# A change to a kernel

A Trainium2 kernel in raw Bass. Each change is traced through the code before it is run; then its result is given, and at the end why.

## The inputs

From the reference program:

~~~python
kernel_name = 'mk_gnn_resnorm_d1_gnn_r8_120e50'
_drawn_inputs = setup_inputs
def setup_inputs(seed: int=0):
    np.random.seed(seed)
    _w = jnp.asarray
    def _rec_inputs():
        import jax
        import jax.numpy as jnp
        _gk = jax.random.key(seed)
        x = -0.000202 + 1 * jax.random.normal(jax.random.fold_in(_gk, 1), (6250, 128), jnp.float32)
        src = jax.random.randint(jax.random.fold_in(_gk, 2), (100000,), 0, 6250, jnp.int32)
        dst = jnp.minimum((6250 * jax.random.uniform(jax.random.fold_in(_gk, 3), (100000,)) ** 2.0).astype(jnp.int32), 49999)
        _o = jnp.argsort(dst, stable=True)
        src = src[_o]
        dst = dst[_o]
        edge_attr_128 = -8.16379e-05 + 0.999858 * jax.random.normal(jax.random.fold_in(_gk, 12), (100000, 128), jnp.float32)
        return (x, src, dst, edge_attr_128)
    x, src, dst, edge_attr_128 = _rec_inputs()
    def _L0_gnn_setup():
        import jax, jax.numpy as jnp
        import numpy as np
        N, E, D = (6250, 100000, 128)
        SLOPE = 0.2
        key = jax.random.key(seed)
        ks = jax.random.split(key, 8)
        x = jax.random.normal(ks[0], (N, D), dtype=jnp.float32)
        alpha = jax.random.normal(ks[1], (E, D), dtype=jnp.float32)
        Wl = jax.random.normal(ks[2], (D, D), dtype=jnp.float32) / np.sqrt(D).astype(np.float32)
        bl = jax.random.normal(ks[3], (D,), dtype=jnp.float32) * 0.01
        Wr = jax.random.normal(ks[4], (D, D), dtype=jnp.float32) / np.sqrt(D).astype(np.float32)
        br = jax.random.normal(ks[5], (D,), dtype=jnp.float32) * 0.01
        src = jax.random.randint(ks[6], (E,), 0, N, dtype=jnp.int64)
        dst = jax.random.randint(ks[7], (E,), 0, N, dtype=jnp.int64)
        return {'x': x, 'alpha': alpha, 'Wl': Wl, 'bl': bl, 'Wr': Wr, 'br': br, 'src': src, 'dst': dst}
    _L0_gnn_all = _L0_gnn_setup()
    _L0_gnn_in = {k: v for k, v in _L0_gnn_all.items() if k in ('Wl', 'bl', 'Wr', 'br')}
    del _L0_gnn_all
    return {'x': x, 'src': src, 'dst': dst, 'edge_attr_128': edge_attr_128, 'L0_gnn_Wl': _L0_gnn_in['Wl'], 'L0_gnn_bl': _L0_gnn_in['bl'], 'L0_gnn_Wr': _L0_gnn_in['Wr'], 'L0_gnn_br': _L0_gnn_in['br']}
def setup_inputs(seed=0):
    import zlib
    import numpy as np
    out = dict(_drawn_inputs(seed))
    spreads = {}
    factors = {'L0_gnn_bl': 8.0, 'L0_gnn_br': 8.0}
    for name, (base, spread) in spreads.items():
        noise = np.random.default_rng([zlib.crc32(name.encode()), seed]).standard_normal(out[name].shape)
        drawn = base * np.exp(spread * noise) if base else spread * noise
        out[name] = jnp.asarray(drawn.astype(out[name].dtype))
    for name, factor in factors.items():
        out[name] = (out[name] * factor).astype(out[name].dtype)
    return out
~~~

## The kernel

This version passes the check below. Parts that the changes do not touch are left out, as marked.

~~~python
def build_gnn_layer(nc, x, src, dst, edge_attr, w_left, b_left, w_right, b_right, out):
    from contextlib import ExitStack
    import concourse.bass as bass
    from concourse import mybir
    f32, i32, bf16 = mybir.dt.float32, mybir.dt.int32, mybir.dt.bfloat16
    ALU = mybir.AluOpType
    ACT = mybir.ActivationFunctionType
    EngineType = mybir.EngineType
    P = 128
    N, D = x.shape
    E = src.shape[0]
    BLOCKS = -(-N // P)
    ROWS_LAST = N - (BLOCKS - 1) * P
    WIDE = 4
    CHUNKS = -(-E // (8 * P)) * 8
    SHORT = CHUNKS * P - E
    CR, SR = CHUNKS // 8, SHORT // 8
    SPLIT = SHORT * (P - 1)
    PAIRS = CHUNKS + BLOCKS - 1
# ... lines 20 to 32 stand in the diff
    TINY = 1.0e-15
    FAR = 16384.0
    CW = 2 * P + 1
# ... lines 36 to 41 stand in the diff
    READY = [(CH * (c + 1) + CHUNKS - 2) // WIDE for c in range(CH)]
    assert D == P and SHORT % 8 == 0 and PAIRS % 8 == 0 and BLOCKS % CH == 0
    assert CR <= P and PR <= P and ROWS_LAST < P and SPLIT + (CHUNKS - SHORT) * P == E
    rows_dram = nc.dram_tensor("gather_rows", [N, ROW], f32, kind="Internal").ap()
    chunk_dram = nc.dram_tensor("chunk_rows", [CHUNKS, CW], i32, kind="Internal").ap()
    line_dram = nc.dram_tensor("step_lines", [STEPS, 5 * GE], bf16, kind="Internal").ap()
    ctx = ExitStack()
    with ctx:
        def sb(name, shape, dt=f32):
            return ctx.enter_context(nc.sbuf_tensor(name, shape, dt))
        def pb(name, shape=(P, 512), dt=f32):
# ... lines 53 to 67 stand in the diff
        nodeT = sb("nodeT", [P, P], bf16)
# ... lines 69 to 75 stand in the diff
        z = sb("z", [P, GE])
        gap = sb("gap", [P, 2])
        factor = sb("factor", [P, 2])
        had = sb("had", [P, 2, 1])
        ex = sb("ex", [P, 2, 2, WIDE, D])
        step_t = sb("step_t", [P, STEPS * 4], i32)
# ... lines 82 to 108 stand in the diff
        step_f = sb("step_f", [PR, 4, 2, 4])
        step_i = sb("step_i", [PR, 4, 2, 4], i32)
        stats = sb("stats", [P, CH, 6])
        mv = sb("mv", [P, 2, CH, 2])
        logs = sb("logs", [P, 2, CH])
# ... lines 114 to 120 stand in the diff
        iota_i = xg_f[:, 0:PAIRS].bitcast(i32)
# ... lines 122 to 132 stand in the diff
        halves = lambda a: a.rearrange("p (s j) e -> p s (j e)", s=2)
        y = attr_f[:, 0:2 * CH * D].rearrange("p (c b d) -> p c b d", c=2, b=CH)
# ... lines 135 to 141 left out
        ps_left = [ps_sT, ps_u[0]]
        ps_right = [ps_u[1][:, :], ps_q[:, :], ps_w[:, 0, :], ps_w[:, 1, :]]
        ps_wT = ps_q
        ps_count = ps_w
        ps_col = ps_w[:, 1, 400:408]
# ... lines 147 to 160 stand in the diff
        line_in = [sem(f"line_in{i}") for i in range(LINES)]
        edge_in = [sem(f"edge_in{i}") for i in range(EDGES)]
        rows_in = [sem(f"rows_in{i}") for i in range(SLOTS)]
        q_ps = sem("q_ps"); qT_ps = sem("qT_ps"); oh_ok = sem("oh_ok"); ohT_ok = sem("ohT_ok")
        u_ps = sem("u_ps"); v_ok = sem("v_ok"); s_ok = sem("s_ok"); sT_ps = sem("sT_ps")
        F_ok = sem("F_ok"); B_ok = sem("B_ok"); z_ok = sem("z_ok"); gap_ok = sem("gap_ok"); fixed = sem("fixed"); had_ok = sem("had_ok")
# ... lines 167 to 173 stand in the diff
              .rearrange("p (b d) -> p b d", b=CH) for c in range(CH)]
        SURE = "the tables are counted on the chip from dst, whose values are nodes"
        def regs(engine, at, tops):
            loaded = nc.values_load_multi_w_load_instructions(
                at, engines=[engine], min_val=0, max_val=max(tops), skip_runtime_bounds_check_because=SURE)[1]
            return [nc.s_assert_within(a, min_val=0, max_val=b, skip_runtime_bounds_check_because=SURE)
                    for a, b in zip(loaded, tops)]
        LAST = (SPARE, BLOCKS * P, P, BLOCKS * P)
        def has(k):
            return 0 <= k < STEPS
        block = ctx.enter_context(nc.Block())
# ... lines 185 to 191 stand in the diff
                b0, b1 = c * CH, min((c + 1) * CH, BLOCKS - 1)
                if c == CH - 1:
                    sp.wait_ge(c_set, 1)
                    sp.dma_start(x_all[0:ROWS_LAST, BLOCKS - 1, :], x[(BLOCKS - 1) * P:N, :])\
# ... lines 196 to 221 stand in the diff
                if k >= ATTRS:
                    sp.wait_ge(v_ok, k - ATTRS + 1)
                for i in range(WIDE):
                    sp.dma_start(attr[:, k % ATTRS, i, :], edge_attr[bass.ds(first[i], P), :])\
# ... lines 226 to 255 left out
            for c in range(CH):
                b0, b1 = c * CH, min((c + 1) * CH, BLOCKS - 1)
                sp.wait_ge(msg_ok, STEPS - SLOTS + 1 + c)
                if c == CH - 1:
                    sp.dma_start(xf[c][0:ROWS_LAST, CH - 1, :], x[(BLOCKS - 1) * P:N, :]).then_inc(xf_in[c], 16)
                sp.dma_start(xf[c][:, 0:b1 - b0, :],
                             x[b0 * P:b1 * P, :].rearrange("(b p) d -> p b d", p=P)).then_inc(xf_in[c], 16)
# ... lines 263 to 268 stand in the diff
                sp.dma_start(out[b0 * P:b1 * P, :].rearrange("(b p) d -> p b d", p=P),
                             y[:, c % 2, 0:b1 - b0, :]).then_inc(out_s[c % 2], 16)
            sp.wait_ge(out_s[0], 16 * 5)
            sp.wait_ge(out_s[1], 16 * 3)
        @block.gpsimd
        def _(pool):
# ... lines 275 to 287 left out
            G = nc.gpsimd
# ... lines 289 to 295 left out
            for j, source in ((1, n2), (2, iota_n)):
                after(G.tensor_scalar(n_part[:, :], source[:, :], ident[:, j:j + 1], None, ALU.mult))
                after(G.tensor_tensor(total[:, :], total[:, :], n_part[:, :], ALU.add))
# ... lines 299 to 305 stand in the diff
                pool.indirect_dma_start(
                    out=pair_i[:, t, :], out_offset=None, in_=chunk_dram,
# ... lines 308 to 314 stand in the diff
                if k == 5:
                    pool.wait_ge(lines_out, 16)
# ... lines 317 to 320 left out
                for i in range(WIDE):
                    pool.indirect_dma_start(
# ... lines 323 to 334 stand in the diff
            pe.wait_ge(c_set, 1)
            pe.wait_ge(w_in_s, 32)
            for h in range(2):
                nc.tensor.transpose(ps_wT[:, h * D:(h + 1) * D], w_in[:, h, :], ident[:, :]).then_inc(wT_ps, 1)
            def flip(q):
# ... lines 340 to 344 left out
                for b in blocks:
                    last = nc.tensor.transpose(ps_x[q % 2][:, (b % QUAD) * P:(b % QUAD + 1) * P],
                                               x_all[:, b, :], ident[:, :])
                last.then_inc(xT_ps, 1)
            def left(q):
                pe.wait_ge(xT_sb, q + 1)
                if q >= 2:
# ... lines 352 to 376 stand in the diff
                last.then_inc(t_ps, 1)
            flip(0)
            flip(1)
            pe.wait_ge(wT_sb, 1)
            for q in range(QUADS):
# ... lines 382 to 384 left out
                if q in (1, 2):
                    for j in range(0, 4) if q == 1 else range(4, 8):
                        pe.wait_ge(hits_ok, j + 1)
                        for t in range(8):
                            last = nc.tensor.matmul(ps_col[0:PR, t:t + 1], hits[:, j, t * PR:(t + 1) * PR], ones_b[0:CR, 0:1],
                                                    start=(j == 0 and t == 0), stop=(j == 7), skip_group_check=True)
# ... lines 391 to 407 stand in the diff
            pe.wait_ge(c_set, 2)
            def opening(c):
                pe.wait_ge(xf_in[c], 16 + 16 * (c == CH - 1))
                if c == 0:
                    pe.wait_ge(v_ok, STEPS)
                if c == 1:
                    pe.wait_ge(z_ok, STEPS)
                    pe.wait_ge(oh_ok, STEPS)
                if c == 2:
                    pe.wait_ge(msg_ok, STEPS)
                if c == 3:
# ... lines 419 to 426 stand in the diff
                    at, place = numbers[0:4], numbers[4:8]
                if has(k + 1):
# ... lines 429 to 431 left out
                    for i in range(WIDE):
                        last = nc.tensor.transpose(ps_sT[:, i * P:(i + 1) * P], s[:, (k + 1) % 2, i, :], ident[:, :])
                    last.then_inc(sT_ps, 1)
                if has(k + 4):
# ... lines 436 to 441 left out
                    nc.tensor.matmul(ps_q[:, :], nodeT[:, :], edge[:, j, :], start=True, stop=True).then_inc(qT_ps, 1)
                if has(k + 3):
                    u, j = ps_u[(k + 3) % 2], (k + 3) % SLOTS
# ... lines 445 to 458 stand in the diff
                    if k >= 1:
                        pe.wait_ge(msg_ok, k)
                    for i in range(WIDE):
                        last = nc.tensor.transpose(ps_z[:, i * D:(i + 1) * D], z[:, i * P:(i + 1) * P], ident[:, :])
                    last.then_inc(z_ps, 1)
                if has(k + 1):
# ... lines 465 to 468 left out
                    for i in range(WIDE):
                        last = nc.tensor.matmul(ps_q[:, i * P:(i + 1) * P], edge[:, j, i * P:(i + 1) * P], node[:, :],
                                                start=(i == 0), stop=(i == WIDE - 1), skip_group_check=True)
# ... lines 472 to 478 stand in the diff
                        pe.wait_ge(kept, k - 1)
                    for c in range(2):
                        for i in range(WIDE):
                            columns = ps_w[:, c, 0:P] if i == 0 else ps_w[:, c, bass.ds(place[i], P)]
# ... lines 483 to 502 stand in the diff
                act.dma_start(dst_rows[r0:r1, :, 0:P - 1], bass.AP(dst.tensor, 8 * r0 * (P - 1) - 1,
                                                                  [[8 * (P - 1), r1 - r0], [P - 1, 8], [1, P - 1]]))\
                    .then_inc(p_in, 16)
# ... lines 506 to 514 left out
            def turned(q):
                n = min(QUAD, BLOCKS - q * QUAD)
                act.wait_ge(xT_ps, q + 1)
# ... lines 518 to 567 stand in the diff
                    act.wait_ge(qT_ps, k + 5)
# ... lines 569 to 572 left out
                if has(k - 2):
                    new, at = left_over[k - 2]
                    act.wait_ge(rest_ok, k - 1)
                    nc.scalar.activation(acc[:, :, bass.ds(new, P)], ps_w[:, :, bass.ds(at, P)], ACT.Copy).then_inc(kept, 1)
                if has(k):
# ... lines 578 to 585 left out
                    nc.scalar.activation(gap[:, k % 2:k % 2 + 1], B[:, (k - 1) % 3, GE - 1:GE], ACT.Relu,
                                         bias=B[:, k % 3, 0:1], scale=-1.0).then_inc(gap_ok, 1)
# ... lines 588 to 633 left out
            for c in range(CH):
                act.wait_ge(var_ok, c + 1)
                if c >= 2:
                    act.wait_ge(shift_ok, c - 1)
                nc.scalar.activation(logs[:, c % 2, :], mv[:, c % 2, :, 1], ACT.Ln, bias=eps[:, 0:1]).then_inc(logs_ok, 1)
# ... lines 639 to 650 stand in the diff
        @block.vector
        def _(dve):
            n_dv = [0]
            def chained(ins):
                n_dv[0] += 1
                ins.then_inc(dv, 1)
                dve.wait_ge(dv, n_dv[0])
# ... lines 658 to 664 left out
            V.memset(line[:, :, GE:GE + 2], 0.0).then_inc(const_ok, 1)
            dve.wait_ge(const_ok, 1)
            dve.wait_ge(c_iota, 2)
# ... lines 668 to 716 stand in the diff
            V.tensor_copy(chunk_at[:, :], chunk).then_inc(at_ok, 1)
            V.tensor_tensor(row(5), eight_f[0:PR, :], chunk, ALU.subtract)
            V.tensor_scalar(row(6), chunk, float(SHORT), None, ALU.min)
# ... lines 720 to 722 left out
            V.scalar_tensor_tensor(out=step_f[:, 0, :, :], in0=two(chunk), scalar=float(P), in1=two(row(6)),
                                   op0=ALU.mult, op1=ALU.subtract)
            V.tensor_copy(step_f[:, 1, :, :], two(row(5)))
# ... lines 726 to 735 stand in the diff
            V.memset(B[:, 2, GE - 1:GE], -BIG).then_inc(edge_ok, 1)
            dve.wait_ge(pair_in, 128)
            V.tensor_copy(src_f, pair_i[:, :, 0:P]).then_inc(srcf_ok, 1)
# ... lines 739 to 765 left out
            V.tensor_tensor(sq, halves(rel2), halves(rel2), ALU.mult).then_inc(sq_ok, 1)
# ... lines 767 to 772 stand in the diff
                dve.wait_ge(rows_out[q], 16)
            V.memset(acc[:, :, SPARE:SPARE + 4], 0.0).then_inc(spare_ok, 1)
            dve.wait_ge(spare_ok, 1)
            def body(k):
# ... lines 777 to 804 left out
                if has(k + 2):
# ... lines 806 to 810 left out
                    V.tensor_tensor(v[:, :], ps_u[(k + 2) % 2][:, :], attr[:, j, :, :].rearrange("p i d -> p (i d)"),
                                    ALU.mult).then_inc(v_ok, 1)
            for k in range(-2, STEPS + 1):
# ... lines 814 to 836 stand in the diff
                    dve.wait_ge(var_ok, c)
# ... lines 838 to 845 stand in the diff
                if c >= 2:
                    dve.wait_ge(logs_ok, c - 1)
                    dve.wait_ge(shift_ok, c - 1)
# ... lines 849 to 855 stand in the diff
    import concourse.bacc as bacc
# ... lines 857 to 868 left out
~~~

## The check

Each version is built for the chip and then run in the instruction-level simulator with its race detector on. The run must end, and the outputs must be finite and agree with the reference within bounds. A version can fail by a data race, a semaphore race, a deadlock, NaN or inf, wrong values, a read of memory that it has not written, or a refusal by the build. The simulator fills memory that was never written with NaN and refuses most reads of bytes that still belong to an earlier tile.

## Change 1, to the kernel above

~~~diff
--- before.py
+++ after.py
@@ -20,13 +20,12 @@
     STEPS = PAIRS // WIDE
     PR = PAIRS // 8
     GE = WIDE * P
-    ROW = D + 3 * D // 2
+    ROW = 2 * D
     SLOTS = 8
     ATTRS = 5
     LINES = 5
     EDGES = 8
     FIRST = 6
-    RING = 6
     BIG = 1.0e38
     SLOPE = 0.2
     EPS = 1.0e-5
@@ -36,6 +35,8 @@
     CH = 7
     QUAD = 4
     EARLY = 5
+    SHARED = 8
+    MOST = 5
     QUADS = -(-BLOCKS // QUAD)
     ACC = (BLOCKS + WIDE - 1) * P
     SPARE = ACC
@@ -53,15 +54,13 @@
             return ctx.enter_context(nc.psum_tensor(name, list(shape), dt))
         def sem(name):
             return ctx.enter_context(nc.semaphore(name))
-        right = sb("right", [P, BLOCKS, D])
-        recip = right[:, :, :].rearrange("p b d -> p (b d)")
-        xT_all = right[:, :, :]
+        right = sb("right", [P, BLOCKS, 3, D], bf16)
+        right_f = right[:, :, :, :].rearrange("p b h d -> p (b h d)")
+        recip = right_f[:, 0:2 * BLOCKS * D].bitcast(f32)
+        xT_all = right_f[:, BLOCKS * D:3 * BLOCKS * D].bitcast(f32).rearrange("p (b d) -> p b d", b=BLOCKS)
         acc = sb("acc", [P, 2, ACC + 4])
-        acc_f = acc[:, :, :].rearrange("p c n -> p (c n)")
-        x_all = acc_f[:, 0:BLOCKS * D].rearrange("p (b d) -> p b d", b=BLOCKS)
-        ring = acc_f[:, BLOCKS * D:BLOCKS * D + RING * QUAD * (ROW - D)].rearrange("p (r b d) -> p r b d", r=RING, b=QUAD)
-        ring_h = acc_f[:, BLOCKS * D:BLOCKS * D + RING * QUAD * (ROW - D)].bitcast(bf16)\
-            .rearrange("p (r b h d) -> p r b h d", r=RING, b=QUAD, h=3)
+        table = acc[:, :, :].rearrange("p c n -> p (c n)")[:, 0:BLOCKS * ROW].rearrange("p (b c) -> p b c", b=BLOCKS)
+        x_all, left_all = table[:, :, 0:D], table[:, :, D:ROW]
         attr = sb("attr", [P, ATTRS, WIDE, D])
         line = sb("line", [P, LINES, GE + 2], bf16)
         edge = sb("edge", [P, EDGES, GE], bf16)
@@ -69,7 +68,7 @@
         xg = sb("xg", [P, SLOTS, WIDE, ROW])
         srcT = sb("srcT", [P, PAIRS], i32)
         onehot = sb("onehot", [P, 3, WIDE, P])
-        onehotT = sb("onehotT", [P, 2, WIDE * P])
+        onehotT = sb("onehotT", [P, 2, WIDE * P], bf16)
         v = sb("v", [P, WIDE * D])
         s = sb("s", [P, 2, WIDE, D])
         B = sb("B", [P, 3, GE])
@@ -82,27 +81,24 @@
         step_pe = sb("step_pe", [33, STEPS + 4, 8], i32)
         ident = sb("ident", [P, P])
         minus = sb("minus", [P, P])
-        ident_b = sb("ident_b", [P, P], bf16)
+        minus_b = sb("minus_b", [P, P], bf16)
         ones = sb("ones", [P, 1])
-        ones_b = sb("ones_b", [P, P], bf16)
+        ones_b = sb("ones_b", [P, 1], bf16)
         iota_n = sb("iota_n", [P, P])
         iota_p = sb("iota_p", [P, P], i32)
         node = sb("node", [P, P], bf16)
         n2 = sb("n2", [P, P])
         total = sb("total", [P, P])
         n_part = sb("n_part", [P, P])
-        whole = sb("whole", [3, P])
         node_h = sb("node_h", [P, P], bf16)
         node_c = sb("node_c", [P, 1])
-        bias3 = sb("bias3", [3, QUAD, D], bf16)
         eight_i = sb("eight_i", [P, 8], i32)
         eight_f = sb("eight_f", [P, 8])
-        bias = sb("bias", [3, 2, D])
-        both = sb("both", [3, D])
+        bias = sb("bias", [P, 2, D])
+        both = sb("both", [P, 1, D])
         none = sb("none", [1, 1], i32)
         eps = sb("eps", [P, 1])
         tiny = sb("tiny", [P, 1])
-        both_h = sb("both_h", [3, D], bf16)
         chunk_at = sb("chunk_at", [PR, 8], i32)
         small = sb("small", [PR, 16, 8])
         small_i = sb("small_i", [PR, 4, 8], i32)
@@ -114,7 +110,6 @@
         rstd = sb("rstd", [P, 2, CH])
         shift = sb("shift", [P, 2, CH])
         flat = lambda a: a.rearrange("p s i d -> p (s i d)")
-        rems = [v, z]
         w_in = flat(ex[:, 0, :, :, :])[:, 0:2 * D].rearrange("p (h d) -> p h d", h=2)
         wT = flat(ex[:, 1, :, :, :])[:, 0:2 * D]
         attr_f, xg_f = flat(attr[:, :, :, :]), flat(xg[:, :, :, :])
@@ -122,11 +117,11 @@
         iota_f = xg_f[:, 1024:1024 + PAIRS]
         hits = xg_f[0:CR, 3072:3072 + 4 * PAIRS].bitcast(bf16).rearrange("p (j k) -> p j k", j=8)
         pair_i = attr_f[0:PR, 0:8 * CW].bitcast(i32).rearrange("p (t c) -> p t c", t=8)
-        dst_f = xg_f[0:PR, 9216:10240].rearrange("p (t e) -> p t e", t=8)
-        dst_rows = xg_f[0:CR, 7680:8704].bitcast(i32).rearrange("p (j e) -> p j e", j=8)
+        dst_f = flat(ex[:, 0, :, :, :])[0:PR, :].rearrange("p (t e) -> p t e", t=8)
+        dst_rows = xg_f[0:CR, 6656:7680].bitcast(i32).rearrange("p (j e) -> p j e", j=8)
         prev_dst = dst_rows[:, :, 0]
-        src_f = xg_f[0:PR, 6656:7680].rearrange("p (t e) -> p t e", t=8)
-        lines = xg_f[0:PR, 6656:6656 + 5 * GE].bitcast(bf16).rearrange("p (s h e) -> p s h e", s=2, h=5)
+        src_f = xg_f[0:PR, 2048:3072].rearrange("p (t e) -> p t e", t=8)
+        lines = xg_f[0:PR, 5120:5120 + 5 * GE].bitcast(bf16).rearrange("p (s h e) -> p s h e", s=2, h=5)
         diff = onehot[0:PR, 0:2, :, :].rearrange("p a i n -> p (a i) n")
         rel2 = B[0:PR, 0:2, :].rearrange("p a e -> p (a e)").rearrange("p (t e) -> p t e", t=8)
         sq = s[0:PR, :, :, :].rearrange("p a i d -> p a (i d)")
@@ -147,14 +142,14 @@
         ps_t = [ps_z, ps_F]
         ps_y = [(ps_u[0][:, :], ps_u[1][:, :]), (ps_sT[:, :], ps_q[:, :]),
                 (ps_z[:, :], ps_F[:, :]), (ps_w[:, 0, :], ps_w[:, 1, :])]
-        c_set = sem("c_set"); c_id = sem("c_id"); c_iota = sem("c_iota"); c_done = sem("c_done"); node_ok = sem("node_ok"); p_in = sem("p_in"); x_out = sem("x_out"); none_ok = sem("none_ok")
+        c_set = sem("c_set"); c_id = sem("c_id"); c_iota = sem("c_iota"); c_done = sem("c_done"); node_ok = sem("node_ok"); p_in = sem("p_in"); none_ok = sem("none_ok")
         w_in_s = sem("w_in_s"); b_in_s = sem("b_in_s"); x_in = [sem(f"x_in{i}") for i in range(CH)]
         chunks_out = sem("chunks_out"); hits_ok = sem("hits_ok");
         col_ps = sem("col_ps"); at_ok = sem("at_ok"); pair_in = sem("pair_in"); srcf_ok = sem("srcf_ok")
         rel_ok = sem("rel_ok"); sq_ok = sem("sq_ok"); high_ok = sem("high_ok"); t_ps = sem("t_ps"); src_sb = sem("src_sb"); lines_ok = sem("lines_ok")
         lines_out = sem("lines_out"); step_ok = sem("step_ok"); step_in = sem("step_in")
-        right_ps = sem("right_ps"); r_ok = sem("r_ok"); zero_ok = sem("zero_ok"); wT_ps = sem("wT_ps"); wT_sb = sem("wT_sb")
-        xT_ps = sem("xT_ps"); xT_sb = sem("xT_sb"); h_ps = sem("h_ps"); hi_ok = sem("hi_ok"); left_ok = sem("left_ok"); mid_ok = sem("mid_ok"); lo_ok = sem("lo_ok"); bias_ok = sem("bias_ok"); edge_ok = sem("edge_ok");
+        right_ps = sem("right_ps"); r_ok = sem("r_ok"); rv_ok = sem("rv_ok"); zero_ok = sem("zero_ok"); wT_ps = sem("wT_ps"); wT_sb = sem("wT_sb")
+        xT_ps = sem("xT_ps"); xT_sb = sem("xT_sb"); h_ps = sem("h_ps"); left_ok = sem("left_ok"); high_r = sem("high_r"); mid_ps = sem("mid_ps"); mid_r = sem("mid_r"); low_ps = sem("low_ps"); bias_ok = sem("bias_ok"); edge_ok = sem("edge_ok");
         rows_out = [sem(f"rows_out{i}") for i in range(QUADS)]; dv = sem("dv"); const_ok = sem("const_ok")
         spare_ok = sem("spare_ok")
         attr_in = [sem(f"attr_in{i}") for i in range(ATTRS)]
@@ -167,7 +162,7 @@
         z_ps = sem("z_ps"); e_ok = sem("e_ok"); e2_ok = sem("e2_ok"); factor_ok = sem("factor_ok"); msg_ok = sem("msg_ok")
         sums_ps = sem("sums_ps"); kept = sem("kept"); rest_ok = sem("rest_ok")
         xf_in = [sem(f"xf_in{i}") for i in range(CH)]
-        ratio_ok = sem("ratio_ok"); recip_ok = sem("recip_ok"); near_ok = sem("near_ok"); log_ok = sem("log_ok"); half_ok = sem("half_ok"); num_ok = sem("num_ok"); o_ps = sem("o_ps"); shift_ok = sem("shift_ok")
+        ratio_ok = sem("ratio_ok"); recip_ok = sem("recip_ok"); near_ok = sem("near_ok"); log_ok = sem("log_ok"); late_ok = sem("late_ok"); two_ok = sem("two_ok"); yv_ok = sem("yv_ok"); o_ps = sem("o_ps"); shift_ok = sem("shift_ok")
         stats_ok = sem("stats_ok"); rstd_ok = sem("rstd_ok"); y_ok = sem("y_ok"); var_ok = sem("var_ok"); logs_ok = sem("logs_ok")
         out_s = [sem("out_s0"), sem("out_s1")]
         xf = [xg[:, c, :, :].rearrange("p i d -> p (i d)")[:, 0:CH * D]
@@ -185,7 +180,7 @@
         @block.sync
         def _(sp):
             for h, b_in in ((0, b_left), (1, b_right)):
-                sp.dma_start(bias[:, h, :], b_in.rearrange("(a n) -> a n", a=1).broadcast_to([3, D])).then_inc(b_in_s, 16)
+                sp.dma_start(bias[:, h, :], b_in.rearrange("(a n) -> a n", a=1).broadcast_to([P, D])).then_inc(b_in_s, 16)
             sp.dma_start(w_in[:, 0, :], w_left).then_inc(w_in_s, 16)
             sp.dma_start(w_in[:, 1, :], w_right).then_inc(w_in_s, 16)
             for c in range(CH):
@@ -196,26 +191,33 @@
                         .then_inc(x_in[c], 16)
                 sp.dma_start(x_all[:, b0:b1, :],
                              x[b0 * P:b1 * P, :].rearrange("(b p) d -> p b d", p=P)).then_inc(x_in[c], 16)
+                if c == 1:
+                    sp.dma_start(chunk_dram[0:SHORT, 0:P], bass.AP(src.tensor, 0, [[P - 1, SHORT], [1, P]])).then_inc(chunks_out, 16)
+                    sp.dma_start(chunk_dram[SHORT:CHUNKS, 0:P], src[SPLIT:E].rearrange("(c e) -> c e", e=P)).then_inc(chunks_out, 16)
+                    sp.dma_start(chunk_dram[1:SHORT, P:CW], bass.AP(dst.tensor, P - 2, [[P - 1, SHORT - 1], [1, P + 1]]))\
+                        .then_inc(chunks_out, 16)
+                    sp.dma_start(chunk_dram[SHORT:CHUNKS, P:CW], bass.AP(dst.tensor, SPLIT - 1, [[P, CHUNKS - SHORT], [1, P + 1]]))\
+                        .then_inc(chunks_out, 16)
+                    sp.dma_start(chunk_dram[0:1, P + 1:CW], dst[0:P].rearrange("(a e) -> a e", a=1)).then_inc(chunks_out, 16)
+                    sp.wait_ge(none_ok, 1)
+                    sp.dma_start(chunk_dram[0:1, P:P + 1], none[:, :]).then_inc(chunks_out, 16)
             last128 = (BLOCKS - 1) * P
-            sp.dma_start(chunk_dram[0:SHORT, 0:P], bass.AP(src.tensor, 0, [[P - 1, SHORT], [1, P]])).then_inc(chunks_out, 16)
-            sp.dma_start(chunk_dram[SHORT:CHUNKS, 0:P], src[SPLIT:E].rearrange("(c e) -> c e", e=P)).then_inc(chunks_out, 16)
-            sp.dma_start(chunk_dram[1:SHORT, P:CW], bass.AP(dst.tensor, P - 2, [[P - 1, SHORT - 1], [1, P + 1]]))\
-                .then_inc(chunks_out, 16)
-            sp.dma_start(chunk_dram[SHORT:CHUNKS, P:CW], bass.AP(dst.tensor, SPLIT - 1, [[P, CHUNKS - SHORT], [1, P + 1]]))\
-                .then_inc(chunks_out, 16)
-            sp.dma_start(chunk_dram[0:1, P + 1:CW], dst[0:P].rearrange("(a e) -> a e", a=1)).then_inc(chunks_out, 16)
-            sp.wait_ge(none_ok, 1)
-            sp.dma_start(chunk_dram[0:1, P:P + 1], none[:, :]).then_inc(chunks_out, 16)
             for q in range(QUADS):
-                sp.wait_ge(lo_ok, q + 1)
+                sp.wait_ge(left_ok, q + 1)
                 b0, b1 = q * QUAD, min((q + 1) * QUAD, BLOCKS - 1)
                 if q == QUADS - 1:
-                    sp.dma_start(rows_dram[last128:N, D:ROW], ring[0:ROWS_LAST, q % RING, 0, :]).then_inc(rows_out[q], 16)
+                    sp.dma_start(rows_dram[last128:N, :], table[0:ROWS_LAST, BLOCKS - 1, :]).then_inc(rows_out[q], 16)
                 else:
-                    sp.dma_start(rows_dram[b0 * P:b1 * P, D:ROW].rearrange("(b p) d -> p b d", p=P),
-                                 ring[:, q % RING, :, :]).then_inc(rows_out[q], 16)
-                sp.dma_start(rows_dram[b0 * P:min((q + 1) * QUAD * P, N), 0:D], x[b0 * P:min((q + 1) * QUAD * P, N), :])\
-                    .then_inc(x_out, 16)
+                    sp.dma_start(rows_dram[b0 * P:b1 * P, :].rearrange("(b p) c -> p b c", p=P),
+                                 table[:, b0:b1, :]).then_inc(rows_out[q], 16)
+            sp.wait_ge(step_ok, 1)
+            for i, row in ((0, 0), (3, 96)):
+                sp.dma_start(step_t[row:row + 1, :].rearrange("a (p c) -> a p c", p=PR),
+                             step_i[:, i, :, :].rearrange("p s c -> p (s c)")).then_inc(step_in, 16)
+            sp.wait_ge(zero_ok, 1)
+            sp.dma_start(step_pe[32:33, 0:STEPS, 0:4].rearrange("a (p s) c -> a p s c", s=2), step_i[:, 1, :, :]).then_inc(step_in, 16)
+            sp.dma_start(step_pe[32:33, 4:STEPS + 4, 4:8].rearrange("a (p s) c -> a p s c", s=2), step_i[:, 2, :, :])\
+                .then_inc(step_in, 16)
             sp.wait_ge(step_in, 64)
             def attr_of(k):
                 first = regs(EngineType.SP, step_t[0:1, 4 * k:4 * k + 4], (E - P,) * 4)
@@ -263,6 +265,7 @@
             for c in range(CH):
                 b0, b1 = c * CH, min((c + 1) * CH, BLOCKS - 1)
                 sp.wait_ge(y_ok, c + 1)
+                sp.wait_ge(yv_ok, c + 1)
                 if c == CH - 1:
                     sp.dma_start(out[(BLOCKS - 1) * P:N, :], y[0:ROWS_LAST, c % 2, CH - 1, :])\
                         .then_inc(out_s[c % 2], 16)
@@ -299,7 +302,8 @@
             after(G.tensor_tensor(node_c[:, :], ident[:, 3:4], ident[:, 4:5], ALU.add))
             G.tensor_scalar(nodeT[:, :], total[:, :], node_c[:, 0:1], None, ALU.add).then_inc(node_ok, 1)
             G.tensor_scalar(node[:, :], total[:, :], node_c[:, 0:1], ident[:, 5:6], ALU.add, ALU.add).then_inc(node_ok, 1)
-            G.tensor_copy(ident_b[:, :], ident[:, :]).then_inc(node_ok, 1)
+            pool.wait_ge(c_set, 2)
+            G.tensor_copy(minus_b[:, :], minus[:, :]).then_inc(node_ok, 1)
             pool.wait_ge(chunks_out, 96)
             pool.wait_ge(at_ok, 1)
             for t in range(8):
@@ -308,7 +312,6 @@
                     in_offset=bass.IndirectOffsetOnAxis(ap=chunk_at[:, t:t + 1], axis=0),
                 ).then_inc(pair_in, 16)
             pool.wait_ge(src_sb, 2)
-            pool.wait_ge(x_out, 16 * QUADS)
             for q in range(QUADS):
                 pool.wait_ge(rows_out[q], 16)
             for k in range(STEPS):
@@ -323,12 +326,16 @@
                         out=xg[:, k % SLOTS, i, :], out_offset=None, in_=rows_dram,
                         in_offset=bass.IndirectOffsetOnAxis(ap=srcT[:, k * WIDE + i:k * WIDE + i + 1], axis=0),
                     ).then_inc(rows_in[k % SLOTS], 16)
-            for c in range(EARLY):
+            for c in range(CH):
                 cols = slice(c * CH * P, (c + 1) * CH * P)
                 pool.wait_ge(recip_ok, c + 1)
-                nc.gpsimd.tensor_tensor(acc[:, 1, cols], acc[:, 1, cols], recip[:, cols], ALU.mult)
-                nc.gpsimd.tensor_tensor(acc[:, 0, cols], acc[:, 0, cols], recip[:, cols], ALU.mult)\
-                    .then_inc(near_ok, 1)
+                G.tensor_tensor(acc[:, 1, cols], acc[:, 1, cols], recip[:, cols], ALU.mult).then_inc(near_ok, 1)
+                G.tensor_tensor(acc[:, 0, cols], acc[:, 0, cols], recip[:, cols], ALU.mult).then_inc(near_ok, 1)
+                if c < EARLY:
+                    pool.wait_ge(near_ok, 2 * c + 2)
+                    G.tensor_scalar(acc[:, 0, cols], acc[:, 0, cols], -2.0, None, ALU.add).then_inc(two_ok, 1)
+                    pool.wait_ge(two_ok, c + 1)
+                    G.tensor_tensor(acc[:, 1, cols], acc[:, 1, cols], acc[:, 0, cols], ALU.mult).then_inc(ratio_ok, 1)
         @block.tensor
         def _(pe):
             pe.wait_ge(c_id, 2)
@@ -352,25 +359,38 @@
                     pe.wait_ge(left_ok, q - 1)
                 n = min(QUAD, BLOCKS - q * QUAD)
                 for i in range(n):
-                    nc.tensor.matmul(ps_left[q % 2][:, i * D:(i + 1) * D], xT_all[:, q * QUAD + i, :],
-                                     wT[:, 0:D], start=(i == 0), stop=False, skip_group_check=True)
-                if q == 0:
-                    pe.wait_ge(bias_ok, 1)
-                    pe.wait_ge(const_ok, 1)
-                nc.tensor.matmul(ps_left[q % 2][:, 0:n * D], ones_b[0:3, :], bias3[:, 0:n, :],
-                                 start=False, stop=True, skip_group_check=True).then_inc(h_ps, 1)
+                    last = nc.tensor.matmul(ps_left[q % 2][:, i * D:(i + 1) * D], xT_all[:, q * QUAD + i, :],
+                                            wT[:, 0:D], start=(i == 0), stop=(i == n - 1), skip_group_check=True)
+                last.then_inc(h_ps, 1)
             def right_of(q):
                 if q == 1:
                     pe.wait_ge(wT_sb, 1)
                 if q == 3:
                     pe.wait_ge(at_ok, 1)
-                if q >= 4:
+                if 4 <= q < 4 + SHARED:
                     pe.wait_ge(r_ok, q - 3)
+                if q >= 4 + SHARED:
+                    pe.wait_ge(rv_ok, q - 3 - SHARED)
                 n = min(QUAD, BLOCKS - q * QUAD)
                 for i in range(n):
                     last = nc.tensor.matmul(ps_right[q % 4][:, i * D:(i + 1) * D], xT_all[:, q * QUAD + i, :],
-                                            wT[:, D:2 * D], start=(i == 0), stop=(i == n - 1), skip_group_check=True)
+                                            wT[:, D:2 * D], start=(i == 0), stop=False, skip_group_check=True)
                 last.then_inc(right_ps, 1)
+            def less(q, h):
+                if h == 0:
+                    pe.wait_ge(high_r, q + 1)
+                else:
+                    pe.wait_ge(mid_r, q + 1)
+                n = min(QUAD, BLOCKS - q * QUAD)
+                nc.tensor.matmul(ps_right[q % 4][:, 0:n * D], minus_b[:, :], right[:, q * QUAD:q * QUAD + n, h, :],
+                                 start=False, stop=(h == 1), skip_group_check=True).then_inc(mid_ps if h == 0 else low_ps, 1)
+            def rights(t):
+                if t < QUADS:
+                    right_of(t)
+                if 0 <= t - 1 < QUADS:
+                    less(t - 1, 0)
+                if 0 <= t - 2 < QUADS:
+                    less(t - 2, 1)
             def across(tile, t0, bank):
                 for t in range(4):
                     last = nc.tensor.transpose(bank[:, t * PR:(t + 1) * PR], tile[:, t0 + t, :], ident[0:PR, 0:PR])
@@ -391,17 +411,18 @@
                     if q == 2:
                         last.then_inc(col_ps, 1)
             pe.wait_ge(xT_sb, QUADS)
-            for q in range(4):
-                right_of(q)
+            pe.wait_ge(node_ok, 3)
+            rights(0)
+            rights(1)
             pe.wait_ge(srcf_ok, 1)
             across(src_f, 0, ps_t[0])
             across(src_f, 4, ps_t[1])
-            for q in range(4, QUADS):
-                right_of(q)
-            pe.wait_ge(lo_ok, QUADS)
-            pe.wait_ge(r_ok, QUADS)
+            for t in range(2, QUADS + 2):
+                rights(t)
+            pe.wait_ge(left_ok, QUADS)
+            pe.wait_ge(r_ok, SHARED)
+            pe.wait_ge(rv_ok, QUADS - SHARED)
             pe.wait_ge(edge_ok, 1)
-            pe.wait_ge(node_ok, 3)
             pe.wait_ge(src_sb, 2)
             pe.wait_ge(spare_ok, 1)
             pe.wait_ge(step_in, 64)
@@ -419,8 +440,20 @@
                     pe.wait_ge(kept, STEPS)
                 if c >= 4:
                     pe.wait_ge(y_ok, c - 3)
+                    pe.wait_ge(yv_ok, c - 3)
                 for bank, b0, n in zip(ps_y[c % 4], (0, QUAD), (QUAD, CH - QUAD)):
                     nc.tensor.matmul(bank[:, 0:n * D], ident[:, :], xf[c][:, b0:b0 + n, :], start=True, stop=False)
+            def products(c):
+                if c < EARLY:
+                    pe.wait_ge(ratio_ok, c + 1)
+                else:
+                    pe.wait_ge(late_ok, c - EARLY + 1)
+                for bank, b0, n in zip(ps_y[c % 4], (0, QUAD), (QUAD, CH - QUAD)):
+                    for i in range(n):
+                        at = (c * CH + b0 + i) * P
+                        last = nc.tensor.matmul(bank[:, i * D:(i + 1) * D], acc[:, 1, at:at + P],
+                                                minus[:, :], start=False, stop=(i == n - 1))
+                last.then_inc(o_ps, 1)
             def body(k):
                 if has(k + 3) or has(k - 1):
                     numbers = regs(EngineType.PE, step_pe[32:33, k + 3, :], (BLOCKS - 1,) * 4 + ((WIDE - 1) * P,) * 4)
@@ -445,14 +478,13 @@
                     if k >= -1:
                         pe.wait_ge(v_ok, k + 2)
                     pe.wait_ge(rows_in[j], 64 * ((k + 3) // SLOTS + 1))
-                    rows = xg[:, j, :, D:ROW].bitcast(bf16)
-                    for h in range(3):
-                        nc.tensor.matmul(u[:, :], ident_b[:, :], rows[:, :, h * D:(h + 1) * D], start=(h == 0), stop=False)
+                    nc.tensor.matmul(u[:, :], ident[:, :], xg[:, j, :, D:ROW], start=True, stop=False)
                     pe.wait_ge(ohT_ok, k + 4)
                     for i in range(WIDE):
-                        last = nc.tensor.matmul(u[:, i * D:(i + 1) * D], onehotT[:, (k + 3) % 2, i * P:(i + 1) * P],
-                                                right[:, bass.ds(at[i], 1), :].rearrange("p a d -> p (a d)"),
-                                                start=False, stop=(i == WIDE - 1))
+                        for h in range(3):
+                            last = nc.tensor.matmul(u[:, i * D:(i + 1) * D], onehotT[:, (k + 3) % 2, i * P:(i + 1) * P],
+                                                    right[:, bass.ds(at[i], 1), h, :].rearrange("p a d -> p (a d)"),
+                                                    start=False, stop=(i == WIDE - 1 and h == 2))
                     last.then_inc(u_ps, 1)
                 if has(k):
                     pe.wait_ge(z_ok, k + 1)
@@ -472,7 +504,8 @@
                     last.then_inc(q_ps, 1)
                 if has(k - 1):
                     if k == STEPS:
-                        opening(0)
+                        opening(1)
+                        products(0)
                     pe.wait_ge(oh_ok, k)
                     pe.wait_ge(msg_ok, k)
                     if k >= 2:
@@ -483,20 +516,18 @@
                             last = nc.tensor.matmul(columns, ex[:, (k - 1) % 2, c, i, :], onehot[:, (k - 1) % 3, i, :],
                                                     start=(i == 0), stop=(i == WIDE - 1), skip_group_check=True)
                     last.then_inc(sums_ps, 1)
+                    if k == STEPS - 2:
+                        opening(0)
             for k in range(-4, STEPS + 1):
                 body(k)
-            for c in range(CH):
-                if c + 1 < CH and c + 1 < 4:
-                    opening(c + 1)
-                if c >= 4:
-                    opening(c)
-                pe.wait_ge(ratio_ok, c + 1)
-                for bank, b0, n in zip(ps_y[c % 4], (0, QUAD), (QUAD, CH - QUAD)):
-                    for i in range(n):
-                        at = (c * CH + b0 + i) * P
-                        last = nc.tensor.matmul(bank[:, i * D:(i + 1) * D], acc[:, 1, at:at + P],
-                                                minus[:, :], start=False, stop=(i == n - 1))
-                last.then_inc(o_ps, 1)
+            opening(2)
+            products(1)
+            products(2)
+            opening(3)
+            products(3)
+            for c in range(4, CH):
+                opening(c)
+                products(c)
         @block.scalar
         def _(act):
             for r0, r1 in ((1, 33), (33, SR)):
@@ -518,50 +549,36 @@
                 nc.scalar.activation(xT_all[:, q * QUAD:q * QUAD + n, :],
                                      ps_x[q % 2][:, 0:n * P].rearrange("p (i n) -> p i n", i=n),
                                      ACT.Copy).then_inc(xT_sb, 1)
-            def right_copy(q):
+            def piece(q, h):
                 n = min(QUAD, BLOCKS - q * QUAD)
-                act.wait_ge(right_ps, q + 1)
-                nc.scalar.activation(right[:, q * QUAD:q * QUAD + n, :],
-                                     ps_right[q % 4][:, 0:n * D].rearrange("p (i d) -> p i d", i=n), ACT.Copy).then_inc(r_ok, 1)
-            def high(q):
-                n = min(QUAD, BLOCKS - q * QUAD)
-                act.wait_ge(h_ps, q + 1)
-                if q >= RING:
-                    act.wait_ge(rows_out[q - RING], 16)
-                nc.scalar.activation(ring_h[:, q % RING, 0:n, 0, :],
-                                     ps_left[q % 2][:, 0:n * D].rearrange("p (i d) -> p i d", i=n), ACT.Copy).then_inc(hi_ok, 1)
-            def mid(q):
-                n = min(QUAD, BLOCKS - q * QUAD)
-                act.wait_ge(left_ok, q + 1)
-                nc.scalar.activation(ring_h[:, q % RING, 0:n, 1, :], rems[q % 2][:, 0:n * D].rearrange("p (i d) -> p i d", i=n),
-                                     ACT.Copy).then_inc(mid_ok, 1)
+                if h == 0:
+                    act.wait_ge(right_ps, q + 1)
+                elif h == 1:
+                    act.wait_ge(mid_ps, q + 1)
+                else:
+                    act.wait_ge(low_ps, q + 1)
+                nc.scalar.activation(right[:, q * QUAD:q * QUAD + n, h, :],
+                                     ps_right[q % 4][:, 0:n * D].rearrange("p (i d) -> p i d", i=n), ACT.Copy)\
+                    .then_inc((high_r, mid_r, r_ok)[h], 1)
+            def pieces(t):
+                if t < QUADS:
+                    piece(t, 0)
+                if 0 <= t - 1 < QUADS:
+                    piece(t - 1, 1)
+                if 0 <= t - 2 < SHARED:
+                    piece(t - 2, 2)
             turned(0)
             turned(1)
-            for q in range(QUADS):
-                high(q)
-                if q + 2 < QUADS:
-                    turned(q + 2)
-                if q >= 1:
-                    mid(q - 1)
-            mid(QUADS - 1)
-            for q in range(6):
-                right_copy(q)
-            act.wait_ge(step_ok, 1)
-            act.wait_ge(zero_ok, 1)
-            for i, row in ((0, 0), (3, 96)):
-                act.dma_start(step_t[row:row + 1, :].rearrange("a (p c) -> a p c", p=PR),
-                              step_i[:, i, :, :].rearrange("p s c -> p (s c)")).then_inc(step_in, 16)
-            act.dma_start(step_pe[32:33, 0:STEPS, 0:4].rearrange("a (p s) c -> a p s c", s=2), step_i[:, 1, :, :]).then_inc(step_in, 16)
-            act.dma_start(step_pe[32:33, 4:STEPS + 4, 4:8].rearrange("a (p s) c -> a p s c", s=2), step_i[:, 2, :, :])\
-                .then_inc(step_in, 16)
-            for q in range(6, 8):
-                right_copy(q)
+            for q in range(2, QUADS):
+                turned(q)
+            for t in range(6):
+                pieces(t)
             act.wait_ge(rel_ok, 1)
             nc.scalar.activation(lines[:, :, 1, :], halves(rel2), ACT.Copy, scale=-2.0).then_inc(high_ok, 1)
             act.wait_ge(sq_ok, 1)
             nc.scalar.activation(lines[:, :, 2, :], sq, ACT.Copy).then_inc(high_ok, 1)
-            for q in range(8, QUADS):
-                right_copy(q)
+            for t in range(6, QUADS + 1):
+                pieces(t)
             left_over = {}
             def body(k):
                 if has(k + 4):
@@ -639,12 +656,13 @@
                 act.wait_ge(logs_ok, c + 1)
                 if c >= 2:
                     act.wait_ge(y_ok, c - 1)
+                    act.wait_ge(yv_ok, c - 1)
                 nc.scalar.activation(rstd[:, c % 2, :], logs[:, c % 2, :], ACT.Exp, scale=-0.5).then_inc(rstd_ok, 1)
                 act.wait_ge(rstd_ok, c + 1)
                 act.wait_ge(shift_ok, c + 1)
                 if c >= 2:
                     act.wait_ge(out_s[c % 2], 16 * (c // 2))
-                for b in range(CH):
+                for b in range(MOST):
                     last = nc.scalar.activation(y[:, c % 2, b, :], ps_y[c % 4][b // QUAD][:, (b % QUAD) * D:(b % QUAD + 1) * D],
                                                 ACT.Identity, bias=shift[:, c % 2, b:b + 1], scale=rstd[:, c % 2, b:b + 1])
                 last.then_inc(y_ok, 1)
@@ -668,49 +686,28 @@
             V.tensor_copy(eight_f[:, :], eight_i[:, :])
             chained(V.tensor_copy(iota_f, iota_i))
             dve.wait_ge(b_in_s, 32)
-            dve.wait_ge(c_id, 2)
-            chained(V.tensor_tensor(both[:, :], bias[:, 0, :], bias[:, 1, :], ALU.add))
-            chained(V.tensor_copy(both_h[:, :], both[:, :]))
-            chained(V.tensor_scalar(whole[:, :], both_h[:, :], ident[0:3, 0:1], None, ALU.mult))
-            for j in (1, 2):
-                chained(V.tensor_tensor(both[:, :], both[:, :], both_h[:, :], ALU.subtract))
-                chained(V.tensor_copy(both_h[:, :], both[:, :]))
-                chained(V.scalar_tensor_tensor(out=whole[:, :], in0=both_h[:, :], scalar=ident[0:3, j:j + 1], in1=whole[:, :],
-                                               op0=ALU.mult, op1=ALU.add))
-            V.tensor_copy(bias3[:, :, :], whole[:, None, :].broadcast_to([3, QUAD, D])).then_inc(bias_ok, 1)
-            V.memset(edge[:, :, :], 1.0)
-            V.memset(step_pe[32:33, 0:4, 4:8], 0)
-            V.memset(step_pe[32:33, STEPS:STEPS + 4, 0:4], 0).then_inc(zero_ok, 1)
+            V.tensor_tensor(both[:, 0, :], bias[:, 0, :], bias[:, 1, :], ALU.add).then_inc(bias_ok, 1)
             def block_of(dest, i_tile, source, parts):
                 chained(V.tensor_scalar(i_tile[0:parts, 0, :], source, 0, None, ALU.max))
                 chained(V.tensor_scalar(i_tile[0:parts, 1, :], i_tile[0:parts, 0, :], 7, None, ALU.arith_shift_right))
                 chained(V.tensor_copy(dest, i_tile[0:parts, 1, :]))
             row = lambda i: small[:, i, :]
-            def rest(q):
+            def left(q):
                 n = min(QUAD, BLOCKS - q * QUAD)
-                dve.wait_ge(hi_ok, q + 1)
-                if q >= 2:
-                    dve.wait_ge(lo_ok, q - 1)
-                V.tensor_tensor(rems[q % 2][:, 0:n * D].rearrange("p (i d) -> p i d", i=n),
-                                ps_left[q % 2][:, 0:n * D].rearrange("p (i d) -> p i d", i=n),
-                                ring_h[:, q % RING, 0:n, 0, :], ALU.subtract).then_inc(left_ok, 1)
-            def low(q):
-                n = min(QUAD, BLOCKS - q * QUAD)
-                dve.wait_ge(mid_ok, q + 1)
-                V.tensor_tensor(ring_h[:, q % RING, 0:n, 2, :], rems[q % 2][:, 0:n * D].rearrange("p (i d) -> p i d", i=n),
-                                ring_h[:, q % RING, 0:n, 1, :], ALU.subtract).then_inc(lo_ok, 1)
+                dve.wait_ge(h_ps, q + 1)
+                if q == 0:
+                    dve.wait_ge(bias_ok, 1)
+                V.tensor_tensor(left_all[:, q * QUAD:q * QUAD + n, :], ps_left[q % 2][:, 0:n * D].rearrange("p (i d) -> p i d", i=n),
+                                both[:, :, :].broadcast_to([P, n, D]), ALU.add).then_inc(left_ok, 1)
             dve.wait_ge(p_in, 80)
             block_of(small[0:CR, 0, :], small_i, prev_dst, CR)
             chained(V.tensor_tensor(small[0:CR, 1, :], eight_f[0:CR, :], small[0:CR, 0, :], ALU.add))
             for j in range(8):
                 V.tensor_scalar(hits[:, j, :], iota_f[0:CR, :], small[0:CR, 1, j:j + 1], None, ALU.is_ge)\
                     .then_inc(hits_ok, 1)
-                if j == 3:
-                    rest(0)
-            rest(1)
-            low(0)
-            rest(2)
-            low(1)
+                if j in (3, 6):
+                    left(j // 4)
+            left(2)
             chunk, first128, own = row(2), row(3), row(4)
             dve.wait_ge(col_ps, 1)
             chained(V.tensor_scalar(chunk, ps_col[0:PR, :], -1.0, None, ALU.add))
@@ -726,10 +723,12 @@
             V.tensor_tensor(step_f[:, 2, :, :], two(first128), two(first128)[:, :, 0:1].broadcast_to([PR, 2, 4]),
                             ALU.subtract)
             V.tensor_scalar(step_f[:, 3, :, 3], two(first128)[:, :, 0], float(P), None, ALU.add)
-            for q in range(3, QUADS + 1):
-                if q < QUADS:
-                    rest(q)
-                low(q - 1)
+            for q in range(3, QUADS):
+                left(q)
+                if q == 5:
+                    V.memset(edge[:, :, :], 1.0)
+                    V.memset(step_pe[32:33, 0:4, 4:8], 0)
+                    V.memset(step_pe[32:33, STEPS:STEPS + 4, 0:4], 0).then_inc(zero_ok, 1)
             chained(V.memset(lines[:, :, 4, :], 0.0))
             V.tensor_copy(lines[:, :, 4, :].rearrange("p s (j e) -> p s j e", j=4)[:, :, :, P - 1], two(row(7))).then_inc(lines_ok, 1)
             V.memset(stats[:, :, :], 0.0).then_inc(lines_ok, 1)
@@ -767,6 +766,11 @@
             V.tensor_scalar(lines[:, :, 0, :], halves(diff), -BIG, None, ALU.mult).then_inc(lines_ok, 1)
             dve.wait_ge(high_ok, 2)
             V.tensor_tensor(lines[:, :, 3, :], sq, lines[:, :, 2, :], ALU.subtract).then_inc(lines_ok, 1)
+            for q in range(SHARED, QUADS):
+                n = min(QUAD, BLOCKS - q * QUAD)
+                dve.wait_ge(low_ps, q + 1)
+                V.tensor_copy(right[:, q * QUAD:q * QUAD + n, 2, :], ps_right[q % 4][:, 0:n * D].rearrange("p (i d) -> p i d", i=n))\
+                    .then_inc(rv_ok, 1)
             dve.wait_ge(edge_ok, 1)
             dve.wait_ge(step_in, 64)
             for q in range(QUADS):
@@ -814,23 +818,24 @@
                 body(k)
             def ratio(c):
                 cols = slice(c * CH * P, (c + 1) * CH * P)
-                if c < EARLY:
-                    dve.wait_ge(near_ok, c + 1)
-                else:
-                    dve.wait_ge(recip_ok, c + 1)
-                    V.tensor_tensor(acc[:, 0, cols], acc[:, 0, cols], recip[:, cols], ALU.mult)
-                    V.tensor_tensor(acc[:, 1, cols], acc[:, 1, cols], recip[:, cols], ALU.mult).then_inc(num_ok, 1)
-                    dve.wait_ge(num_ok, c - EARLY + 1)
+                dve.wait_ge(near_ok, 2 * c + 2)
                 V.scalar_tensor_tensor(out=acc[:, 1, cols], in0=acc[:, 0, cols], scalar=-2.0, in1=acc[:, 1, cols],
-                                       op0=ALU.add, op1=ALU.mult).then_inc(ratio_ok, 1)
+                                       op0=ALU.add, op1=ALU.mult).then_inc(late_ok, 1)
             def shifted(c):
                 dve.wait_ge(rstd_ok, c + 1)
                 if c >= 2:
                     dve.wait_ge(y_ok, c - 1)
+                    dve.wait_ge(yv_ok, c - 1)
                 V.scalar_tensor_tensor(out=shift[:, c % 2, :], in0=mv[:, c % 2, :, 0], scalar=-1.0,
                                        in1=rstd[:, c % 2, :], op0=ALU.mult, op1=ALU.mult).then_inc(shift_ok, 1)
-            ratio(0)
-            ratio(1)
+            def some(c):
+                dve.wait_ge(shift_ok, c + 1)
+                if c >= 2:
+                    dve.wait_ge(out_s[c % 2], 16 * (c // 2))
+                for b in range(MOST, CH):
+                    last = V.tensor_scalar(y[:, c % 2, b, :], ps_y[c % 4][b // QUAD][:, (b % QUAD) * D:(b % QUAD + 1) * D],
+                                           rstd[:, c % 2, b:b + 1], shift[:, c % 2, b:b + 1], ALU.mult, ALU.add)
+                last.then_inc(yv_ok, 1)
             for c in range(CH):
                 dve.wait_ge(o_ps, c + 1)
                 if c >= 1:
@@ -838,8 +843,8 @@
                 for b in range(CH):
                     last = V.bn_stats(stats[:, b, :], ps_y[c % 4][b // QUAD][:, (b % QUAD) * D:(b % QUAD + 1) * D])
                 last.then_inc(stats_ok, 1)
-                if c + 2 < CH:
-                    ratio(c + 2)
+                if c in (1, 2):
+                    ratio(c + 4)
                 if c >= 1:
                     shifted(c - 1)
                 dve.wait_ge(stats_ok, c + 1)
@@ -849,7 +854,10 @@
                 for b in range(CH):
                     last = V.bn_aggr(mv[:, c % 2, b, :], stats[:, b, :])
                 last.then_inc(var_ok, 1)
+                if c >= 1:
+                    some(c - 1)
             shifted(CH - 1)
+            some(CH - 1)
 _OUTS = [((6250, 128), "float32")]
 def kernel(x, src, dst, edge_attr_128, L0_gnn_Wl, L0_gnn_bl, L0_gnn_Wr, L0_gnn_br):
     import numpy as np
~~~

### Trace

1. Hunks. Constants: BLOCKS 49, CHUNKS 784, PAIRS 832, STEPS 208, PR 104, CR 98, QUADS 13.
- `ROW` 320 to 256; `RING` goes; `SHARED` 8, `MOST` 5.
- `right` becomes bf16 [P,49,3,128]; `recip`, `xT_all` alias it; `table`, `x_all`, `left_all` alias `acc`.
- `onehotT` bf16; `minus_b` replaces `ident_b`; `ones_b` [P,1]; `bias`, `both` on 128 partitions.
- `dst_f` moves into `ex[:,0]`; `dst_rows`, `src_f`, `lines` move within `xg_f`.
- New semaphores `rv_ok`, `high_r`, `mid_ps`, `mid_r`, `low_ps`, `late_ok`, `two_ok`, `yv_ok`.
- SP: chunk DMAs earlier, rows from `table`, step DMAs, `yv_ok` wait.
- Pool: `minus_b`; ratio work, `near_ok` twice per c.
- PE: `left` without bias, `less`, `rights`, `products`, `opening` moved, `u` matmuls.
- ACT: `piece`, `pieces`; `y` for b<5.
- DVE: `left`, memsets moved, low pieces for q 8..12, `ratio`, `some`.

2. `right` against `xT_all`. A block of `right` is 768 bytes, 37632 in all. `xT_all` starts at byte 12544, block b at 12544+512b, ending at 37632. Does a piece overwrite a block PE still needs? Quad q of `right` ends at 3072(q+1); xT quad q+1 starts at 12544+2048(q+1). Overlap needs 1024(q+1)>12544, so q+1≥13. q=11 ends at 36864, below block 48 at 37120. q=12 covers block 48 itself, but `piece(12,0)` waits `right_ps` 13, raised by the last matmul of `right_of(12)`. The Trainium skill, "TensorE: Matmul & The Clock Gate", states that matmuls complete in program order, so all earlier readers are done too. DVE's write of h=2 for q=12 (bytes 37376..37632) follows ACT's `turned(12)` write through `xT_sb` 13, PE and `low_ps` 13.

3. `rights`/`pieces` chain. PE at t: `right_of(t)`, `less(t-1,0)` waits `high_r` t, `less(t-2,1)` waits `mid_r` t-1. ACT at t: `piece(t,0)` waits `right_ps` t+1, `piece(t-1,1)` waits `mid_ps` t, `piece(t-2,2)` waits `low_ps` t-1. Each wait is raised one trip earlier or within the trip by the other side. ACT runs t to 13: `piece(12,1)` at t=13 gives `mid_r` 13 for `less(12,1)` at t=14. `r_ok` reaches 8 (q 0..7); `rv_ok` reaches 5. Bank reuse: `right_of(4)` waits `r_ok` 1 (q=0), `right_of(11)` waits 8 (q=7), `right_of(12)` waits `rv_ok` 1 (q=8, same bank 0). On one bank PE, ACT, PE, ACT, PE, reader alternate by semaphore. `start=True` is on i==0 only, the other i overwrite cleared columns, and `less` adds over all written columns. fp32 minus bf16 pieces gives high+mid+low.

4. Cycle through DVE? DVE's low loop comes after `dve.wait_ge(high_ok, 2)`; ACT raises `high_ok` after `pieces(0..5)` and after `rel_ok`, `sq_ok`. `pieces(5)` needs PE `rights(5)`, which needs `srcf_ok` (DVE, earlier), `at_ok`, `r_ok` 2. None needs `rv_ok`. `across` still follows `srcf_ok`. The DVE waits between `srcf_ok` and `sq_ok` are left out. DVE `left(0)` needs `h_ps` 1, which PE gives before it waits on `hits_ok`; `left(1)` at j=6 needs `h_ps` 2 and PE's q=1 count waits only `hits_ok` 1..4; `left(2)` follows all eight. The order of `left(q)` within PE's loop is left out. ACT's `turned` no longer waits on DVE directly, though it still does through PE.

5. `table`. 49×256=12544 floats, `acc` holds 2×6660. `x_all` fills 0:128, `left_all` 128:256. The SP read waits `left_ok` q+1, which follows `h_ps`, `xT_sb`, `xT_ps` and `flip`'s wait on `x_in` (left out), so the x half is covered. Block 48 sends 106 rows. DVE waits `rows_out[q]` before `spare_ok`, PE waits `spare_ok`, and ACT's `acc` writes follow PE sums. Dropping `x_out` is safe because `rows_out` now carries both halves. ACT's first `piece` on a `ps_right` bank follows all PE `left` matmuls; `ps_u[1]` is not a `ps_left` bank.

6. Aliases in `xg_f` (8192 floats). `iota_f` 1024..1856, `src_f` 2048..3072, `hits` 3072..6400, `lines` 5120..7680, `dst_rows` 6656..7680. `lines` overlaps `hits` and `dst_rows`. Its first DVE write follows `col_ps`, so PE's `hits` reads are done; `dst_rows` DMA landed by `p_in` 80. DVE's own `hits` writes are followed by PE reads and `col_ps`. The gather into slot k%8 covers 1024 floats per slot: k=0..4 cover 0..5120, k=5 starts at 5120, and `if k == 5: pool.wait_ge(lines_out, 16)` guards it exactly. Slot 2 overwrites `src_f` after `src_sb` 2. `xf[c]` needs 896 ≤ 1024.

7. `dst_f` in `ex[:,0]` overlaps `w_in`, read by the first PE transposes. The `dst_f` write follows `col_ps`, a later matmul increment, which orders it. `wT` is in `ex[:,1]`, untouched.

8. Step DMAs. SP waits `step_ok` 1 and `zero_ok` 1; `zero_ok` comes at q==5 of DVE's loop, independent of anything SP issues after that wait. Memset regions of `step_pe` are disjoint from the DMA regions. `step_in` totals 64. `none_ok` wait on SP now precedes x loads c≥2; its raiser is left out. The `edge` memset precedes `zero_ok`, `step_in`.

9. Tail. `opening(0)` runs in body(206) and waits `xf_in[0]`, needing `msg_ok` 201, and `v_ok` 208. DVE gives `v_ok` 208 in body(205), from `u_ps` 208 in PE body(204). Banks `ps_u` are then free. `opening(1)` at k=208 waits `z_ok`, `oh_ok` 208, both independent of the last sums. `products(0)` waits `ratio_ok` 1: Pool needs `recip_ok` 1, tied to `READY[0]`=(7+782)//4=197, of the 208 steps. Pool finishes its gathers for k=207 needing about `msg_ok` 200. No cycle shows. `recip` overwrites `right` bytes while `u` matmuls read it; the passing code aliased alike but bytes now map differently: cols c=0 are bytes 0..3584, blocks 0..4 of `right`, earlier nodes than blocks 0..6; c=6 ends at 25088, block 32. Each write hits blocks no later than before, but `bass.ds(at[i])` is dynamic and the ACT wait is left out.

10. Pool ratio. `near_ok` 2c+2 covers both multiplies; `two_ok` orders the add before the product; the add's overwrite of `acc[:,0]` follows `near_ok`. DVE `ratio(5)` waits 12, `ratio(6)` 14; `late_ok` 1, 2 feed `products(5)`, `(6)`. They are issued at c=1,2, before `o_ps` 6 is needed. `opening(4)` waits `yv_ok` 1, from `some(0)` in trip c=1, after `ratio(5)`, which needs only `recip_ok` 6. ACT's reciprocal lines are left out.

11. `some` against ACT on PSUM. `ps_y[c%4][b // QUAD]`: ACT reads b=0..4; b=4 is in bank index 1, columns 0..128. DVE `some(c)` reads b=5,6, also bank index 1, columns 128..384. ACT starts after `rstd_ok`, `shift_ok` c+1 and `out_s`; DVE's `some(c)` starts after `shift_ok` c+1 and `out_s`. Does either wait on the other? `some(c)` has no `y_ok` c+1 wait; ACT waits `yv_ok` only c-1. For c=0, ACT's b=4 read of `ps_u[1]` and DVE's b=5,6 reads of `ps_u[1]` are unordered, on all 128 partitions. The Trainium skill, "PSUM — Partial Sum Buffer", states that a ScalarE read with a VectorE read in one bank and quadrant collides, even on disjoint columns. Before the change ACT's reads followed DVE's `bn_stats` through `var_ok`, so no such pair existed.

12. Weighing. Shapes and dtypes of the new operands are legal (bf16 by bf16 matmuls, Pool only on SBUF), and no printed wait closes a cycle. The unordered pair of step 11 exists on every schedule from c=0 of the tail. The forecast is a PSUM bank conflict between ACT's b=4 read and DVE's `some`.

Verdict before the run: it fails with a data race (chance of passing: 35 in 100).

### Result

The version failed with a data race.

~~~text
PsumBankConflict: PSUM bank conflict (core 0): Activation READ(ps_u1) and the earlier DVE READ(ps_u1) both use PSUM bank 1, partitions 0-31, and nothing orders them: the earlier instruction is DVE instruction #1367 and engine Activation is only synchronized with DVE instructions through #1358.
Prior Instruction I-61917 : DVE TensorScalarPtr out=[dt.float32@attr_set+768:[[2560, 128], [1, 128]]] in=[dt.float32@ps_u1_set+256:[[512, 128], [1, 128]], dt.float32@rstd_set+6:[[14, 128], [1, 1]], dt.float32@shift_set+6:[[14, 128], [1, 1]]] op0=AluOpType.mult reverse0=False op1=AluOpType.add reverse1=False apply_transpose=False is_tensor_scalar_addr=False is_scalar_tensor_tensor=False is_tensor_tensor_scan=False negate_second_output=False  update:S[yv_ok]++1
Current Instruction I-57691 : ACT Activation out=[dt.float32@attr_set+512:[[2560, 128], [1, 128]]] in=[dt.float32@ps_u1_set:[[512, 128], [1, 128]], dt.float32@shift_set+4:[[14, 128], [1, 1]], dt.float32@rstd_set+4:[[14, 128], [1, 1]], 0] func=ActivationFunctionType.Identity  update:S[y_ok]++1
~~~

## Trying a fix

Step 11 found this fault: Activation's b=4 read of `ps_u1` (`attr_set+512`) against DVE's b=6 read (`ps_u1_set+256`, instruction #1367; Activation is synchronized through #1358). Splitting at `QUAD`, the bank boundary, separates the engines for every c and retains the division of work.

~~~diff
--- before.py
+++ after.py
@@ -37,5 +37,5 @@
     EARLY = 5
     SHARED = 8
-    MOST = 5
+    MOST = 4
     QUADS = -(-BLOCKS // QUAD)
     ACC = (BLOCKS + WIDE - 1) * P
~~~

With `MOST` at 4, ACT reads only the first bank of each `ps_y` pair and DVE's `some` only the second. Seven blocks of `y` are still written once, and `y_ok` and `yv_ok` keep one increment per trip. `opening` waits for both before a bank returns to PE. The patch adds no wait, so it adds no cycle. Later trips were not reached safely before and remain the main risk. Chance of passing: 87 in 100.

The patched version passed the check.

The pass confirms that splitting at `QUAD` removes the conflict and that no later fault shows in the simulator with these inputs; the patched version was not run on a chip. The patch cures the fault and adds no order. The division of work is not quite retained, as the try had it: one block per trip of ACT's share, b=4, goes to DVE, so five and two blocks become four and three. Making `some(c)` wait for `y_ok` c+1 would also order the readers, at the price of their overlap.

## Why change 1 failed

The rule comes from the Trainium skill, "PSUM — Partial Sum Buffer": two engines in one bank and quadrant at once collide, reads against reads and disjoint columns included. A chip would be harmed when the reads overlap: `PSUM_COLLISION`, status 1004, wrong data (not run). Before the change ACT alone read all seven blocks, after DVE's `bn_stats` through `var_ok`.

The trace in hindsight. Step 11 decided it, with the right bank, engines, columns and trip c=0.

The count in step 9 holds: DVE's `has(k + 2)` is last true at k=205 and PE's `has(k + 3)` at k=204, both before `opening(0)` at k=206.

Steps 4, 5, 8, 9 and 10 rested in part on left-out lines, among them `flip`'s wait, the raiser of `none_ok` and ACT's reciprocal waits. The patched version differs from the failing one only in `MOST` and passed, so the `recip` alias doubt of step 9 and the cycle questions of steps 4 and 10 showed no fault in the simulator.

To carry over. When the evacuation of a PSUM result is split between ScalarE and VectorE, map each index of the split to its bank (`b // QUAD` here) and check that the two engines never share a bank and quadrant or that a semaphore orders the two readers. For blocks that span all 128 partitions, as here, the first means a boundary on a bank edge; disjoint columns of one bank and quadrant still collide when the accesses overlap in time.
